# A change to a kernel

A Trainium2 kernel in raw Bass for eight cores. Each change is traced through the code before it is run; then its result is given, and at the end why.

## The kernel

This version passes the check below.

~~~python
from contextlib import ExitStack
import numpy as np
import concourse.bass as bass
from concourse import mybir
F32 = mybir.dt.float32
F32R = mybir.dt.float32r
I32 = mybir.dt.int32
ALU = mybir.AluOpType
ACT = mybir.ActivationFunctionType
P = 128
CORES = 8
BATCH = 2048
B = BATCH // CORES
HALVES = B // P
F = 27
D = 128
CTX = 16
H1, H2 = 512, 256
PAIRS = F * (F - 1) // 2
ROWS = 1000
CHUNKS = -(-ROWS // P)
ONE_HOT = (2, 3, 11, 12, 20, 21, 22, 23, 25, 26)
UNIT = 2
HOT_UNITS = len(ONE_HOT) // UNIT
RAW_SLOTS = 4
SPLIT_SLOTS = 4
HOT_SLOTS = 3
ACT_CHUNKS = (0, 2, 2, 1, 2)
GATHERED = tuple(f for f in range(F) if f not in ONE_HOT)
SIZES = (4, 4, 4, 4, 1)
assert sum(SIZES) == len(GATHERED)
ROW_ORDER = [(h, k) for h in range(HALVES) for k in range(len(SIZES))]
ROW_UNITS = [GATHERED[sum(SIZES[:k]):sum(SIZES[:k + 1])] for k in range(len(SIZES))]
COLUMNS = ONE_HOT + GATHERED
FS = 32
J = 7
LAST_J = F - 3 * J
CTX_ROWS = slice(F, F + 4)
CTX_J = CTX // 4
STRIP = P // 4
GROUPS = 8
BANKS = 8
X_BANKS = (0, 1)
GRAM_BANKS = range(2, 6)
L1_BANKS = (6, 7, 6, 7)
L2_BANKS = ((0, 1), (2, 3))
Y_BANK = 4
assert GROUPS * len(GRAM_BANKS) == STRIP
ACT_SAMPLES = (0, 1)
DVE_SAMPLES = (2, 3)
T1 = H1 // P
T2 = H2 // P
W3_AT = T1 * H2
B1_AT = W3_AT + T2
B2_AT = B1_AT + T1
REST = B2_AT + T2
WHOLE_UNITS = 1
WHOLE = WHOLE_UNITS * UNIT
assert WHOLE <= RAW_SLOTS
FILLS = (("hot", 0), ("hot", 1), ("row", 0, 0), ("hot", 2), ("row", 0, 1), ("row", 0, 2), ("hot", 3),
         ("row", 0, 3), ("hot", 4), ("row", 0, 4), ("row", 1, 0), ("row", 1, 1), ("row", 1, 2), ("row", 1, 3),
         ("row", 1, 4))
def fills_of(h):
    return 1 + max(i for i, s in enumerate(FILLS) if s[0] == "hot" or s[1] <= h)
def build(nc, ids, hot_ids, ctx_t, tables, hot_tables, w1z, rest, out):
    ctx = ExitStack()
    with ctx:
        def sb(name, shape, dt=F32):
            return ctx.enter_context(nc.sbuf_tensor(name, shape, dt))
        def psum(name, shape):
            return ctx.enter_context(nc.psum_tensor(name, shape, F32))
        def sem(name):
            return ctx.enter_context(nc.semaphore(name))
        ident = sb("ident", [P, P])
        row_of = sb("row_of", [P, CHUNKS])
        minus_row = sb("minus_row", [P, CHUNKS])
        ids_sb = sb("ids_sb", [P, HALVES, F], I32)
        hot_ids_sb = sb("hot_ids_sb", [P, HOT_UNITS, UNIT * B], I32)
        raw = sb("raw", [P, RAW_SLOTS, CHUNKS * D])
        tab_hi = sb("tab_hi", [P, SPLIT_SLOTS, CHUNKS * D], F32R)
        tab_lo = sb("tab_lo", [P, SPLIT_SLOTS, CHUNKS * D], F32R)
        one_hot = sb("one_hot", [P, HOT_SLOTS, CHUNKS, UNIT * B], F32R)
        rows = sb("rows", [P, HALVES, len(GATHERED), D])
        x = sb("x", [P, B, FS])
        z = sb("z", [P, J, B])
        w1 = sb("w1", [P, J, H1])
        rest_sb = sb("rest_sb", [P, REST])
        h1 = sb("h1", [P, T1, B])
        h2 = sb("h2", [P, T2, B])
        y = sb("y", [1, B])
        banks = psum("banks", [P, BANKS, 512])
        y_ps = banks[0:1, Y_BANK, 0:B]
        def w2(k, c):
            return rest_sb[:, k * H2 + c * P:k * H2 + (c + 1) * P]
        def w3(c):
            return rest_sb[:, W3_AT + c:W3_AT + c + 1]
        def b1(t):
            return rest_sb[:, B1_AT + t:B1_AT + t + 1]
        def b2(c):
            return rest_sb[:, B2_AT + c:B2_AT + c + 1]
        ids_loaded = sem("ids_loaded")
        hot_ids_loaded = [sem(f"hot_ids_loaded{u}") for u in range(HOT_UNITS)]
        raw_loaded = [sem(f"raw_loaded{i}") for i in range(RAW_SLOTS)]
        w1_loaded = sem("w1_loaded")
        rest_loaded = sem("rest_loaded")
        ctx_loaded = sem("ctx_loaded")
        gathered = [[sem(f"gathered{h}_{k}") for k in range(len(SIZES))] for h in range(HALVES)]
        stored = sem("stored")
        ident_zero = sem("ident_zero")
        ident_done = sem("ident_done")
        row_done = sem("row_done")
        x_pads_done = sem("x_pads_done")
        z_pads_done = sem("z_pads_done")
        oh_ready = sem("oh_ready")
        oh_act_ready = sem("oh_act_ready")
        distance_done = sem("distance_done")
        minus_row_done = sem("minus_row_done")
        hot_done = sem("hot_done")
        tab_hi_done = sem("tab_hi_done")
        tab_lo_done = sem("tab_lo_done")
        transposed = sem("transposed")
        x_out = sem("x_out")
        gram_ready = sem("gram_ready")
        z_act = sem("z_act")
        z_dve = sem("z_dve")
        l1_ready = sem("l1_ready")
        relu1_act = sem("relu1_act")
        relu1_dve = sem("relu1_dve")
        l2_ready = sem("l2_ready")
        relu2_act = sem("relu2_act")
        relu2_dve = sem("relu2_dve")
        y_ready = sem("y_ready")
        y_done = sem("y_done")
        def half(h):
            return slice(h * P, (h + 1) * P)
        def copy_pairs(engine, copy, h, samples, signal):
            src = banks[:, GRAM_BANKS[0]:GRAM_BANKS[-1] + 1, 0:GROUPS * 2 * F].rearrange(
                "p a (g e m) -> p e m a g", e=2, m=F)
            dst = z[:, :, half(h)].rearrange("p j (s a g) -> p s j a g", s=4, g=GROUPS)
            engine.wait_ge(gram_ready, h + 1)
            for s in samples:
                for q in range(4):
                    nj = J if q < 3 else LAST_J
                    last = copy(dst[32 * q:32 * q + F, s, 0:nj], src[32 * s:32 * s + F, s % 2, q * J:q * J + nj])
            last.then_inc(signal, 1)
        block = ctx.enter_context(nc.Block())
        @block.sync
        def _(sp):
            def load_hot_ids(u):
                sp.dma_start(hot_ids_sb[:, u, :],
                             hot_ids[u:u + 1, :].to_broadcast([P, UNIT * B])).then_inc(hot_ids_loaded[u], 16)
            def load_table(i):
                before = i - RAW_SLOTS
                if 0 <= before < WHOLE:
                    sp.wait_ge(hot_done, before + 1)
                elif before >= 0:
                    sp.wait_ge(tab_lo_done, before - WHOLE + 1)
                sp.dma_start(raw[:, i % RAW_SLOTS, :], hot_tables[i, :, :]).then_inc(raw_loaded[i % RAW_SLOTS], 16)
            sp.dma_start(ids_sb[:, :, :], ids.rearrange("(h p) f -> p h f", p=P)).then_inc(ids_loaded, 16)
            load_hot_ids(0)
            for i in range(RAW_SLOTS):
                load_table(i)
                if i + 1 < HOT_UNITS:
                    load_hot_ids(i + 1)
            sp.wait_ge(z_pads_done, 1)
            sp.dma_start(z[CTX_ROWS, 0:CTX_J, :], ctx_t.rearrange("(r j) b -> r j b", j=CTX_J)).then_inc(ctx_loaded, 16)
            for i in range(RAW_SLOTS, len(ONE_HOT)):
                load_table(i)
            sp.dma_start(w1[:, :, :], w1z).then_inc(w1_loaded, 16)
            sp.dma_start(rest_sb[:, :], rest).then_inc(rest_loaded, 16)
            sp.wait_ge(y_done, 1)
            sp.dma_start(out.rearrange("b o -> o b"), y[:, :]).then_inc(stored, 16)
            sp.wait_ge(stored, 16)
        @block.gpsimd
        def _(pool):
            pool.memset(ident[:, :], 0.0).then_inc(ident_zero, 1)
            pool.wait_ge(ident_zero, 1)
            pool.affine_select(out=ident[:, :], in_=ident[:, :], compare_op=ALU.not_equal, fill=1.0,
                               base=0, pattern=[[-1, P]], channel_multiplier=1).then_inc(ident_done, 1)
            pool.iota(row_of[:, :], pattern=[[1, CHUNKS]], base=0, channel_multiplier=CHUNKS,
                      allow_small_or_imprecise_dtypes=True).then_inc(row_done, 1)
            pool.memset(x[:, :, F:FS], 0.0).then_inc(x_pads_done, 1)
            pool.wait_ge(ids_loaded, 16)
            for h, k in ROW_ORDER:
                for f in ROW_UNITS[k]:
                    pool.indirect_dma_start(
                        out=rows[:, h, GATHERED.index(f), :], out_offset=None, in_=tables[f][:, :],
                        in_offset=bass.IndirectOffsetOnAxis(ap=ids_sb[:, h, f:f + 1], axis=0),
                    ).then_inc(gathered[h][k], 16)
        @block.vector
        def _(dve):
            def compare(u, chunks):
                dve.wait_ge(hot_ids_loaded[u], 16)
                if u >= HOT_SLOTS:
                    dve.wait_ge(hot_done, UNIT * (u - HOT_SLOTS + 1))
                for c in chunks:
                    dve.tensor_scalar(one_hot[:, u % HOT_SLOTS, c, :], hot_ids_sb[:, u, :],
                                      row_of[:, c:c + 1], None, ALU.is_equal).then_inc(oh_ready, 1)
            def split_table(i):
                dve.wait_ge(tab_hi_done, i - WHOLE + 1)
                slot = (i - WHOLE) % SPLIT_SLOTS
                dve.tensor_tensor(tab_lo[:, slot, :], raw[:, i % RAW_SLOTS, :], tab_hi[:, slot, :].bitcast(F32),
                                  ALU.subtract).then_inc(tab_lo_done, 1)
            def copy_z(h):
                copy_pairs(dve, dve.tensor_copy, h, DVE_SAMPLES, z_dve)
            def relu1(h, t):
                if (h, t) == (0, 1):
                    dve.wait_ge(rest_loaded, 16)
                dve.wait_ge(l1_ready, T1 * h + t + 1)
                dve.tensor_scalar(h1[:, t, half(h)], banks[:, L1_BANKS[t], 0:P], b1(t), 0.0,
                                  ALU.add, ALU.max).then_inc(relu1_dve, 1)
            def relu2(h):
                dve.wait_ge(l2_ready, h + 1)
                dve.tensor_scalar(h2[:, 1, half(h)], banks[:, L2_BANKS[h][1], 0:P], b2(1), 0.0,
                                  ALU.add, ALU.max).then_inc(relu2_dve, 1)
            dve.memset(z[:, :, :], 1.0).then_inc(z_pads_done, 1)
            dve.wait_ge(row_done, 1)
            compare(0, range(8))
            compare(1, range(6))
            compare(2, range(6))
            split_table(2)
            split_table(3)
            compare(3, range(5))
            split_table(4)
            compare(3, range(5, 7))
            split_table(5)
            split_table(6)
            split_table(7)
            compare(4, range(6))
            split_table(8)
            split_table(9)
            dve.wait_ge(z_pads_done, 1)
            copy_z(0)
            copy_z(1)
            relu1(0, 1)
            relu1(0, 3)
            relu2(0)
            relu1(1, 1)
            relu1(1, 3)
            relu2(1)
            dve.wait_ge(y_ready, HALVES)
            dve.tensor_copy(y[:, :].rearrange("o (h i s) -> o h s i", h=HALVES, s=4),
                            y_ps.rearrange("o (h s i) -> o h s i", h=HALVES, s=4)).then_inc(y_done, 1)
        @block.scalar
        def _(act):
            act.wait_ge(row_done, 1)
            act.activation(minus_row[:, :], row_of[:, :], ACT.Copy, scale=-1.0).then_inc(minus_row_done, 1)
            def compare(u):
                act.wait_ge(minus_row_done, 1)
                act.wait_ge(hot_ids_loaded[u], 16)
                if u >= HOT_SLOTS:
                    act.wait_ge(hot_done, UNIT * (u - HOT_SLOTS + 1))
                chunks = range(CHUNKS - ACT_CHUNKS[u], CHUNKS)
                for c in chunks:
                    act.activation(one_hot[:, u % HOT_SLOTS, c, :], hot_ids_sb[:, u, :], ACT.Abs,
                                   bias=minus_row[:, c:c + 1]).then_inc(distance_done, 1)
                for n, c in enumerate(chunks):
                    act.wait_ge(distance_done, sum(ACT_CHUNKS[:u]) + n + 1)
                    at = one_hot[:, u % HOT_SLOTS, c, :]
                    act.activation(at, at.bitcast(F32), ACT.Relu, bias=1.0, scale=-1.0).then_inc(oh_act_ready, 1)
            def split_table(i):
                act.wait_ge(raw_loaded[i % RAW_SLOTS], 16 * (i // RAW_SLOTS + 1))
                if i - WHOLE >= SPLIT_SLOTS:
                    act.wait_ge(hot_done, i - SPLIT_SLOTS + 1)
                act.copy(tab_hi[:, (i - WHOLE) % SPLIT_SLOTS, :], raw[:, i % RAW_SLOTS, :]).then_inc(tab_hi_done, 1)
            def copy_x(unit, s0, ns, at):
                c = COLUMNS.index(unit[0])
                act.copy(x[:, s0:s0 + ns, c:c + len(unit)],
                         banks[:, X_BANKS[at % len(X_BANKS)], 0:len(unit) * ns].rearrange("p (f b) -> p b f", b=ns)
                         ).then_inc(x_out, 1)
            def copy_hot(u):
                act.wait_ge(hot_done, UNIT * (u + 1))
                copy_x(ONE_HOT[UNIT * u:UNIT * u + UNIT], 0, B, FILLS.index(("hot", u)))
            def copy_rows(h, k):
                act.wait_ge(transposed, ROW_ORDER.index((h, k)) + 1)
                copy_x(ROW_UNITS[k], h * P, P, FILLS.index(("row", h, k)))
            def copy_z(h):
                copy_pairs(act, act.copy, h, ACT_SAMPLES, z_act)
            def relu1(h, t):
                if (h, t) == (0, 0):
                    act.wait_ge(rest_loaded, 16)
                act.wait_ge(l1_ready, T1 * h + t + 1)
                act.activation(h1[:, t, half(h)], banks[:, L1_BANKS[t], 0:P], ACT.Relu,
                               bias=b1(t)).then_inc(relu1_act, 1)
            def relu2(h):
                act.wait_ge(l2_ready, h + 1)
                act.activation(h2[:, 0, half(h)], banks[:, L2_BANKS[h][0], 0:P], ACT.Relu,
                               bias=b2(0)).then_inc(relu2_act, 1)
            compare(1)
            compare(2)
            split_table(2)
            split_table(3)
            copy_hot(0)
            compare(3)
            split_table(4)
            split_table(5)
            copy_hot(1)
            split_table(6)
            copy_rows(0, 0)
            split_table(7)
            copy_hot(2)
            copy_rows(0, 1)
            split_table(8)
            copy_rows(0, 2)
            split_table(9)
            compare(4)
            copy_hot(3)
            copy_rows(0, 3)
            copy_hot(4)
            copy_rows(0, 4)
            copy_rows(1, 0)
            copy_rows(1, 1)
            act.wait_ge(z_pads_done, 1)
            copy_rows(1, 2)
            copy_rows(1, 3)
            copy_rows(1, 4)
            copy_z(0)
            copy_z(1)
            relu1(0, 0)
            relu1(0, 2)
            relu2(0)
            relu1(1, 0)
            relu1(1, 2)
            relu2(1)
        @block.tensor
        def _(pe):
            def bank_free(fill):
                at = FILLS.index(fill)
                if at >= len(X_BANKS):
                    pe.wait_ge(x_out, at - len(X_BANKS) + 1)
                return banks[:, X_BANKS[at % len(X_BANKS)], :]
            def hot_unit(u):
                dst = bank_free(("hot", u))
                whole = u < WHOLE_UNITS
                for i in range(UNIT):
                    table = UNIT * u + i
                    slot = (table - WHOLE) % SPLIT_SLOTS
                    if whole:
                        pe.wait_ge(raw_loaded[table], 16)
                        parts = [raw[:, table, :]]
                    else:
                        pe.wait_ge(tab_lo_done, table - WHOLE + 1)
                        parts = [tab_hi[:, slot, :], tab_lo[:, slot, :]]
                    for c in range(CHUNKS):
                        if i == 0:
                            own = CHUNKS - ACT_CHUNKS[u]
                            if c < own:
                                pe.wait_ge(oh_ready, CHUNKS * u - sum(ACT_CHUNKS[:u]) + c + 1)
                            else:
                                pe.wait_ge(oh_act_ready, sum(ACT_CHUNKS[:u]) + c - own + 1)
                        hot = one_hot[:, u % HOT_SLOTS, c, i * B:(i + 1) * B]
                        if whole:
                            hot = hot.bitcast(F32)
                        for n, part in enumerate(parts):
                            last = pe.matmul(dst[:, i * B:(i + 1) * B], part[:, c * D:(c + 1) * D], hot,
                                             start=(c == n == 0), stop=(c == CHUNKS - 1 and n == len(parts) - 1))
                    last.then_inc(hot_done, 1)
            def row_unit(h, k):
                dst = bank_free(("row", h, k))
                if (h, k) == (0, 0):
                    pe.wait_ge(ident_done, 1)
                pe.wait_ge(gathered[h][k], 16 * len(ROW_UNITS[k]))
                for i, f in enumerate(ROW_UNITS[k]):
                    last = pe.transpose(dst[:, i * P:(i + 1) * P], rows[:, h, GATHERED.index(f), :], ident[:, :])
                last.then_inc(transposed, 1)
            def gram(h):
                pe.wait_ge(x_out, fills_of(h))
                if h == 0:
                    pe.wait_ge(x_pads_done, 1)
                else:
                    pe.wait_ge(z_act, h)
                    pe.wait_ge(z_dve, h)
                for i in range(STRIP):
                    bank, at = GRAM_BANKS[i // GROUPS], i % GROUPS * 2 * F
                    for s in (0, 2):
                        s0 = h * P + 4 * i + s
                        last = pe.matmul(banks[32 * s:32 * s + 2 * FS, bank, at:at + 2 * F],
                                         x[:, s0:s0 + 2, :].rearrange("p b f -> p (b f)"), x[:, s0:s0 + 2, 0:F],
                                         start=True, stop=True)
                last.then_inc(gram_ready, 1)
            def wait_relu1(h, t):
                pe.wait_ge(relu1_dve if t % 2 else relu1_act, T1 // 2 * h + t // 2 + 1)
            def layer1(h, t):
                if (h, t) == (0, 0):
                    pe.wait_ge(w1_loaded, 16)
                    pe.wait_ge(ctx_loaded, 16)
                if t == 0:
                    pe.wait_ge(z_act, h + 1)
                    pe.wait_ge(z_dve, h + 1)
                if L1_BANKS[t] in L1_BANKS[:t]:
                    wait_relu1(h, t - 2)
                dst = banks[:, L1_BANKS[t], 0:P]
                for j in range(J):
                    last = pe.matmul(dst, w1[:, j, t * P:(t + 1) * P], z[:, j, half(h)],
                                     start=(j == 0), stop=(j == J - 1))
                last.then_inc(l1_ready, 1)
            def layer2(h, t):
                if (h, t) == (0, 0):
                    pe.wait_ge(rest_loaded, 16)
                wait_relu1(h, t)
                for c in range(T2):
                    last = pe.matmul(banks[:, L2_BANKS[h][c], 0:P], w2(t, c), h1[:, t, half(h)],
                                     start=(t == 0), stop=(t == T1 - 1))
                if t == T1 - 1:
                    last.then_inc(l2_ready, 1)
            def layer3(h):
                for c, done in enumerate((relu2_act, relu2_dve)):
                    pe.wait_ge(done, h + 1)
                    last = pe.matmul(y_ps[:, half(h)], w3(c), h2[:, c, half(h)], start=(c == 0), stop=(c == T2 - 1))
                last.then_inc(y_ready, 1)
            hot_unit(0)
            hot_unit(1)
            row_unit(0, 0)
            hot_unit(2)
            row_unit(0, 1)
            row_unit(0, 2)
            hot_unit(3)
            row_unit(0, 3)
            hot_unit(4)
            row_unit(0, 4)
            row_unit(1, 0)
            row_unit(1, 1)
            row_unit(1, 2)
            row_unit(1, 3)
            row_unit(1, 4)
            gram(0)
            gram(1)
            layer1(0, 0)
            layer1(0, 1)
            layer2(0, 0)
            layer1(0, 2)
            layer2(0, 1)
            layer1(0, 3)
            layer2(0, 2)
            layer2(0, 3)
            layer1(1, 0)
            layer1(1, 1)
            layer3(0)
            layer2(1, 0)
            layer1(1, 2)
            layer2(1, 1)
            layer1(1, 3)
            layer2(1, 2)
            layer2(1, 3)
            layer3(1)
def w1_rows():
    unused = PAIRS + CTX
    at = np.full((4, 32, J), unused)
    for q in range(4):
        for j in range(J):
            m = q * J + j
            for n in range(m + 1, F):
                a, b = sorted((COLUMNS[m], COLUMNS[n]))
                at[q, n, j] = a * F - a * (a + 1) // 2 + b - a - 1
    at[0, CTX_ROWS, 0:CTX_J] = PAIRS + np.arange(CTX).reshape(-1, CTX_J)
    assert sorted(at[at != unused]) == [*range(unused)]
    return at.reshape(P, J)
def by_strip(a):
    return a.reshape(len(a), -1, STRIP, 4).swapaxes(2, 3).reshape(len(a), -1)
def by_partition(a):
    return a.reshape(-1, P, a.shape[-1]).transpose(1, 0, 2).reshape(P, -1)
def kernel(**inputs):
    import concourse.bacc as bacc
    from concourse.bass_utils import run_bass_kernel_spmd as run
    nc = bacc.Bacc("TRN2", target_bir_lowering=False, num_devices=CORES)
    arrays = [{} for _ in range(CORES)]
    def given(name, of_core):
        for core in range(CORES):
            arrays[core]["in_" + name] = of_core[core]
        a = of_core[0]
        return nc.dram_tensor("in_" + name, a.shape, mybir.dt.from_np(a.dtype), kind="ExternalInput").ap()
    def repeated(name, a):
        return given(name, [np.ascontiguousarray(a)] * CORES)
    def split(name, a, axis, shape):
        return given(name, [np.ascontiguousarray(part).reshape(shape) for part in np.split(a, CORES, axis)])
    ids = np.asarray(inputs["ids"])
    w1 = np.asarray(inputs["W_top1"])
    padded = np.concatenate([w1, np.zeros((1, H1), w1.dtype)])
    rest = np.concatenate([by_partition(np.asarray(a).reshape(-1, n)) for a, n in (
        (inputs["W_top2"], H2), (inputs["W_top3"], 1), (inputs["b_top1"], 1), (inputs["b_top2"], 1))], 1)
    hot = [np.asarray(inputs[f"tbl_{f}"]) for f in ONE_HOT]
    pad = np.zeros((P * CHUNKS - ROWS, D), hot[0].dtype)
    hot_tables = np.stack([np.concatenate([t, pad]).reshape(P, CHUNKS * D) for t in hot])
    args = [split("ids", ids, 0, (B, F)),
            split("hot_ids", ids.T[list(ONE_HOT)], 1, (HOT_UNITS, UNIT * B)),
            split("ctx_t", by_strip(np.asarray(inputs["dense_ctx"]).T), 1, (CTX, B)),
            {f: repeated(f"tbl_{f}", inputs[f"tbl_{f}"]) for f in GATHERED},
            repeated("hot_tables", hot_tables), repeated("w1z", padded[w1_rows()]), repeated("rest", rest)]
    out = nc.dram_tensor("out_0", (B, 1), F32, kind="ExternalOutput").ap()
    build(nc, *args, out)
    r = run(nc, arrays, core_ids=list(range(CORES)))
    return np.concatenate([r.results[core]["out_0"] for core in range(CORES)])
~~~

## The check

Each version is built for the chip and then run in the instruction-level simulator with its race detector on. The run must end, and the outputs must be finite and agree with the reference within bounds. A version can fail by a data race, a semaphore race, a deadlock, NaN or inf, wrong values, a read of memory that it has not written, or a refusal by the build. The simulator fills memory that was never written with NaN and refuses most reads of bytes that still belong to an earlier tile.

## Change 1, to the kernel above

~~~diff
--- before.py
+++ after.py
@@ -19,15 +19,15 @@
 PAIRS = F * (F - 1) // 2
 ROWS = 1000
 CHUNKS = -(-ROWS // P)
-ONE_HOT = (2, 3, 11, 12, 20, 21, 22, 23, 25, 26)
+ONE_HOT = (0, 2, 3, 6, 11, 12, 20, 21, 22, 23, 25, 26)
 UNIT = 2
 HOT_UNITS = len(ONE_HOT) // UNIT
 RAW_SLOTS = 4
 SPLIT_SLOTS = 4
 HOT_SLOTS = 3
-ACT_CHUNKS = (0, 2, 2, 1, 2)
+ACT_CHUNKS = (0, 2, 2, 1, 2, 2)
 GATHERED = tuple(f for f in range(F) if f not in ONE_HOT)
-SIZES = (4, 4, 4, 4, 1)
+SIZES = (4, 4, 4, 3)
 assert sum(SIZES) == len(GATHERED)
 ROW_ORDER = [(h, k) for h in range(HALVES) for k in range(len(SIZES))]
 ROW_UNITS = [GATHERED[sum(SIZES[:k]):sum(SIZES[:k + 1])] for k in range(len(SIZES))]
@@ -58,8 +58,7 @@
 WHOLE = WHOLE_UNITS * UNIT
 assert WHOLE <= RAW_SLOTS
 FILLS = (("hot", 0), ("hot", 1), ("row", 0, 0), ("hot", 2), ("row", 0, 1), ("row", 0, 2), ("hot", 3),
-         ("row", 0, 3), ("hot", 4), ("row", 0, 4), ("row", 1, 0), ("row", 1, 1), ("row", 1, 2), ("row", 1, 3),
-         ("row", 1, 4))
+         ("row", 0, 3), ("hot", 4), ("row", 1, 0), ("hot", 5), ("row", 1, 1), ("row", 1, 2), ("row", 1, 3))
 def fills_of(h):
     return 1 + max(i for i, s in enumerate(FILLS) if s[0] == "hot" or s[1] <= h)
 def build(nc, ids, hot_ids, ctx_t, tables, hot_tables, w1z, rest, out):
@@ -160,8 +159,8 @@
             load_hot_ids(0)
             for i in range(RAW_SLOTS):
                 load_table(i)
-                if i + 1 < HOT_UNITS:
-                    load_hot_ids(i + 1)
+                load_hot_ids(i + 1)
+            load_hot_ids(5)
             sp.wait_ge(z_pads_done, 1)
             sp.dma_start(z[CTX_ROWS, 0:CTX_J, :], ctx_t.rearrange("(r j) b -> r j b", j=CTX_J)).then_inc(ctx_loaded, 16)
             for i in range(RAW_SLOTS, len(ONE_HOT)):
@@ -229,6 +228,9 @@
             compare(4, range(6))
             split_table(8)
             split_table(9)
+            compare(5, range(6))
+            split_table(10)
+            split_table(11)
             dve.wait_ge(z_pads_done, 1)
             copy_z(0)
             copy_z(1)
@@ -306,14 +308,16 @@
             compare(4)
             copy_hot(3)
             copy_rows(0, 3)
+            split_table(10)
+            split_table(11)
+            compare(5)
             copy_hot(4)
-            copy_rows(0, 4)
             copy_rows(1, 0)
+            copy_hot(5)
             copy_rows(1, 1)
             act.wait_ge(z_pads_done, 1)
             copy_rows(1, 2)
             copy_rows(1, 3)
-            copy_rows(1, 4)
             copy_z(0)
             copy_z(1)
             relu1(0, 0)
@@ -417,12 +421,11 @@
             hot_unit(3)
             row_unit(0, 3)
             hot_unit(4)
-            row_unit(0, 4)
             row_unit(1, 0)
+            hot_unit(5)
             row_unit(1, 1)
             row_unit(1, 2)
             row_unit(1, 3)
-            row_unit(1, 4)
             gram(0)
             gram(1)
             layer1(0, 0)
~~~

### Trace

1. Hunks in order.
   - Constants: `ONE_HOT` grows to 12 fields (0 and 6 added), so `HOT_UNITS` is 6. `ACT_CHUNKS` gets a sixth entry, and `SIZES` becomes (4, 4, 4, 3). `GATHERED`, `ROW_ORDER`, `hot_ids_sb`, `rows` and the hot-id and gather semaphore lists change shape with them, and `COLUMNS` changes its order.
   - `FILLS` drops ("row",0,4) and ("row",1,4) and puts ("hot",5) at index 10. This affects banks 0/1, `x_out` and `fills_of`.
   - SP: id loads 1 to 4 lose their guard, and `load_hot_ids(5)` is added. The table loop now reaches 11.
   - DVE: `compare(5, range(6))` and splits 10 and 11.
   - ACT: splits 10 and 11, `compare(5)` and `copy_hot(5)` are added; two row copies are removed.
   - PE: `hot_unit(5)` is added; two row units are removed.

2. Constants. Fields outside `ONE_HOT` are 1, 4, 5, 7, 8, 9, 10, 13 to 19 and 24, which is 15 and matches 4+4+4+3. `COLUMNS` places hot fields at 0 to 11 and gathered ones at 12 to 26. Hot unit 5 is (25, 26), column 10. Row unit 3 has three fields, the last being 24; it starts at column 24 and ends at 26. The pad columns 27 to 31 stay untouched. `w1_rows` sorts `COLUMNS[m], COLUMNS[n]`, so each pair finds its weight row in the new order.

3. Host arrays. `ids.T[list(ONE_HOT)]` gives each core (12, 256), reshaped to (6, 512), so row u holds two fields side by side. `np.concatenate([t, pad]).reshape(P, CHUNKS * D)` demands exactly 1000 rows in tables 0 and 6. Their sizes come from `setup_inputs`, whose lines are left out; the printed lines give no other row count. `pad` uses `hot[0].dtype`, now table 0's.

4. SBUF space. `hot_ids_sb` goes from 10240 to 12288 bytes per partition and `rows` from 17408 to 15360. The net growth is zero. Semaphores go from five hot-id and ten gather ones to six and eight, which is one fewer.

5. SP loads. The loop runs i = 0..3 with `load_hot_ids(i + 1)`, giving units 1 to 4, and 5 follows; each has its own semaphore. For `load_table(10)`, before = 6, so `tab_lo_done` must be 5, the split of table 6 (6-2+1). For table 11 it must be 6, the split of table 7. Could the DMA overwrite raw slot 2 while ACT still reads table 6? DVE's split 6 waited `tab_hi_done` 5, which follows that ACT copy, so both readers have completed. Slot 2 receives tables 2, 6 and 10, and ACT waits 16*(10//4+1) = 48. Each load follows the consumption of the previous one, so partial increments of two loads never mix.

6. Split slots. Table 10 uses slot 8%4 = 0, previously table 6. ACT waits `hot_done` >= 10-4+1 = 7, and `hot_done` counts tables in PE order: table 6's last matmul makes it 7. Table 11 uses slot 1 and waits 8, the end of table 7. A TensorE stream finishes its matmuls in program order per the Trainium skill's "TensorE: Matmul & The Clock Gate", so the increment on the last matmul covers the earlier reads. DVE's `tab_lo` write has no `hot_done` wait of its own; it waits `tab_hi_done` 9 or 10, whose ACT copies themselves came after the `hot_done` waits. The order is transitive.

7. One-hot slot 2: units 2, then 5. Both engines wait `hot_done` >= 2*(5-3+1) = 6, and the sixth increment is table 5, the last of unit 2. DVE writes chunks 0 to 5 and ACT chunks 6 and 7, disjoint. The ACT relu waits `distance_done` >= 7+n+1, and entries 0 to 4 sum to 0+2+2+1+2 = 7. So each Relu reads a completed Abs.

8. PE counts for unit 5. `oh_ready` base is 40-7 = 33; DVE increments before it are 8+6+6+(5+2)+6 = 33. The first wait is 34 and the last 39, matching six new ones. `oh_act_ready` waits are 8 and 9, after seven earlier ones. `tab_lo_done` waits are 9 and 10. A middle trip, unit 3: base 24-4 = 20, with 8+6+6 = 20 before it. These agree.

9. Fill order. PE runs hot0, hot1, row00, hot2, row01, row02, hot3, row03, hot4, row10, hot5, row11, row12, row13, exactly `FILLS`. ACT's copies run the same sequence, so `x_out` n means fills 0..n-1 are copied. hot5 at index 10 uses bank 0 and waits `x_out` 9, which covers hot4 (index 8, bank 0). row11 at 11 waits 10, covering row10 in bank 1. `transposed` goes row00..03 then row10..13, as `ROW_ORDER.index` counts: (1,0) needs 5. PE and ACT never hold the same bank at once.

10. Does the ACT order make a cycle? ACT sits in `split_table(10)` after `copy_rows(0, 3)`. That copy needs row03, whose bank needs `x_out` 6 (row02 copied), already issued. Split 10 needs `hot_done` 7, already 8 by `copy_hot(3)`, and table 10's load, which needs DVE split 6, placed before `compare(4, ...)`. Split 11 needs DVE split 7. Meanwhile PE's hot4 needs `x_out` 7, DVE compare 4 and splits 8 and 9, and ACT `compare(4)`; none of these waits for ACT's split 10. `compare(5)` needs only 6.

11. Then `copy_hot(4)` waits `hot_done` 10, which PE reaches; row10 needs `x_out` 8, given by row03. `copy_rows(1, 0)` waits for it. hot5 needs DVE splits 10 and 11, whose `tab_hi` came before `copy_hot(4)`. DVE's `compare(5)` wants 6, so DVE is not held by hot5. No cycle remains.

12. Tail. `fills_of(0)` is 1+10 = 11 and covers hot5 and every half-0 row; `fills_of(1)` is 14, the total of copies. ACT may still write samples 128 and up while gram(0) reads samples 0 to 127, in different bytes. Gram writes banks 2 to 5, while copies read 0 and 1. Layer 2 reuses banks 0 and 1 only after `relu1_act`, which follows all copies on ACT. The removed row units took their `gathered` waits along; remaining ones total 16*4 or 16*3, matching the Pool loop.

13. Operand rules. The new instructions repeat existing forms with new indices in range: slot 3 at most, unit 5 of 6. Unit 0 now holds tables 0 and 2 in the unsplit path, with raw slots 0 and 1 indexed by table position.

14. Weighing. No fault was found. The riskiest new access is table 10's overwrite of split slot 0 and raw slot 2, closed by `act.wait_ge(hot_done, i - SPLIT_SLOTS + 1)` and `sp.wait_ge(tab_lo_done, before - WHOLE + 1)`. The residual doubt is the unseen row count of tables 0 and 6. The forecast is a pass.

Verdict before the run: it passes the check (chance of passing: 90 in 100).

### Result

The version passed the check.

## Why change 1 passed

A near version deadlocked:

~~~text
DeadlockException: Deadlock detected!
simulate(): machine quiescent with 5 timeline(s) still parked — deadlock:
  Core 0: DVE is stuck at I-248 (EventSemaphore, just before kernel.py:196): hot_ids_loaded5 (Sem106) is 0 and must be >= 16. Nothing found on this core adds to it.
  Core 0: ACT is stuck at I-372 (EventSemaphore, just before kernel.py:257): hot_ids_loaded5 (Sem106) is 0 and must be >= 16. Nothing found on this core adds to it.
[cut]
~~~

From that version to this one:

~~~diff
--- before.py
+++ after.py
@@ -160,6 +160,6 @@
             for i in range(RAW_SLOTS):
                 load_table(i)
-                if i + 1 < HOT_UNITS:
-                    load_hot_ids(i + 1)
+                load_hot_ids(i + 1)
+            load_hot_ids(5)
             sp.wait_ge(z_pads_done, 1)
             sp.dma_start(z[CTX_ROWS, 0:CTX_J, :], ctx_t.rearrange("(r j) b -> r j b", j=CTX_J)).then_inc(ctx_loaded, 16)
~~~

Field units grow from five to six, but the SP loop `for i in range(RAW_SLOTS):` still makes only four trips. After `load_hot_ids(0)` it loads units 1 to 4, so unit 5's indices would have no load at all. The line `load_hot_ids(5)` supplies it: the DMA adds 16 to `hot_ids_loaded[5]`, and `compare(5, range(6))` on DVE and `compare(5)` on ACT both wait on it with `wait_ge(hot_ids_loaded[u], 16)`.

The near version kept `if i + 1 < HOT_UNITS:` and had no load for unit 5. With `HOT_UNITS` at 6 the guard is true for i = 0 to 3 and adds no trip. Its message says so: `hot_ids_loaded5 (Sem106) is 0 and must be >= 16. Nothing found on this core adds to it`, with DVE and ACT both stuck. By the code, PE then waits for `x_out` 9 in the `bank_free` call of `hot_unit(5)`, because ACT is held before `copy_hot(4)`; the cut message does not show it. Removing the guard changes nothing here; the added call decides.

The rule, a wait needs an increment that reaches it, comes from the code and the message.

The added unit's counts also agree: `oh_ready` starts from 33, `oh_act_ready` from 7, `hot_done` reaches 12, and `fills_of(0)` is 11, covering ("hot", 5).

On a chip. No chip run of this version is shown, and a pass in the simulator leaves that open.

The trace in hindsight. The forecast was right. Step 5 decided it: "giving units 1 to 4, and 5 follows" names the load whose absence stopped the near version, though it did not ask what the old guard alone would have done. Steps 8 and 10 to 11 closed the counts and the possible cycle. Recounted: 40-7 = 33 compares, `hot_done` waits of 7 and 8 for tables 10 and 11, `x_out` 9 before hot5, and SBUF growth of 2048 minus 2048 bytes.



Step 3 rested on left-out lines, the row counts of tables 0 and 6; the pass settles that doubt for this check.

To carry over. When a change raises a unit count, run by hand each load loop whose trip count comes from a different constant, and confirm that every per-unit semaphore gets the increments its waits need; a guard on the new count cannot add trips.
